# A change to a kernel

A Trainium2 kernel in Tile for eight cores. Each change is traced through the code before it is run; then its result is given, and at the end why.

## The inputs

From the reference program:

~~~python
kernel_name = 'mk_decoder_preln_d1_seqx_r4_3774bc'
~~~

The reference program's inputs, by name, type and shape, before any split over the cores:

~~~text
x: bfloat16 [4, 512, 512]
ctx_1024: bfloat16 [4, 512, 256]
L0_attn_w_qkv: bfloat16 [512, 1536]
L0_attn_w_o: bfloat16 [512, 512]
L0_xattn_in_proj_w: bfloat16 [512, 256]
L0_xattn_conv_w: bfloat16 [512, 4]
L0_xattn_conv_b: bfloat16 [512]
L0_xattn_x_proj_w: bfloat16 [48, 512]
L0_xattn_dt_proj_w: bfloat16 [512, 16]
L0_xattn_dt_proj_b: bfloat16 [512]
L0_xattn_A_log: bfloat16 [512, 16]
L0_xattn_D: bfloat16 [512]
L0_ffn_w_fc: bfloat16 [2048, 512]
L0_ffn_w_proj: bfloat16 [512, 2048]
~~~

## The kernel

This version passes the check below.

~~~python
import functools
from contextlib import ExitStack
import ml_dtypes
import numpy as np
from concourse import bass, mybir
from concourse.libnrt import (
    PhysicalAddress,
    get_dma_mask_from_physical,
    logical_to_physical_core_id,
)
from concourse.kernels.custom_comms.operand import DstId, remote_transfer
from concourse.kernels.custom_comms.subchip_allgather import plan
AF = mybir.ActivationFunctionType
ALU = mybir.AluOpType
AX = mybir.AxisListType
F32 = mybir.dt.float32
BF16 = mybir.dt.bfloat16
NODE = 128
def input_shard_spec():
    batch = ("core_a", "core_b")
    chip = ("core_a", "core_b", "hbm")
    return {
        "x": (batch, None, None),
        "ctx_1024": (batch, None, None),
        "L0_xattn_dt_proj_w": ("hbm", None),
        "L0_xattn_dt_proj_b": ("hbm",),
        "L0_xattn_A_log": ("hbm", None),
        "L0_xattn_D": ("hbm",),
        "L0_ffn_w_fc": (chip, None),
        "L0_ffn_w_proj": (None, chip),
    }
def _tables():
    P = 128
    perm = np.zeros((P, P), np.float32)
    for c in range(P):
        d = c % 32
        if d < 16:
            perm[c + 16, c] = -1.0
        else:
            perm[c - 16, c] = 1.0
    k = np.arange(P)[:, None]
    q = np.arange(P)[None, :]
    mask = np.where(k <= q, 0.0, -1e30).astype(np.float32)
    inv = (1.0 / 10000.0 ** (np.arange(0, 32, 2, dtype=np.float32) / np.float32(32))).astype(np.float32)
    t = np.arange(512, dtype=np.float32)
    fr = (t[None, :] * inv[np.arange(P) % 16][:, None]).astype(np.float32)
    return np.concatenate([perm, mask, np.cos(fr), np.sin(fr)], axis=1).astype(ml_dtypes.bfloat16)
def kernel(tc, ins, outs):
    nc = tc.nc
    out = outs[0]
    with ExitStack() as es:
        sb = es.enter_context(tc.sbuf_pool(name="sb", bufs=1))
        wk = es.enter_context(tc.sbuf_pool(name="wk", bufs=3))
        ps = es.enter_context(tc.psum_pool(name="ps", bufs=2))
        dr = es.enter_context(tc.tile_pool(name="dr", bufs=1, space=bass.MemoryType.DRAM))
        share = {"cbc": "sA", "cenT": "sA2", "cen": "sA", "dB": "sB", "hT": "sB", "dg": "sD", "qk": "sD", "xin": "sE",
                 "w_mine": "sE", "x_t": "sF", "tern": "sF", "ctx_t": "sG", "on": "sG", "inw": "sH", "otT": "sH",
                 "inT": "sJ", "xhT": "sJ", "scr": "sK", "u": "sL", "sg": "sL", "qpad": "sM", "x2s": "sM"}
        def S(shape, dt, name):
            return sb.tile(shape, dt, name=name, tag=share.get(name, name))
        def PT(shape, dt, tag, bufs):
            return ps.tile(shape, dt, name=tag, tag=tag, bufs=bufs)
        def misc(shape, dt=F32):
            return PT(shape, dt, "misc", 2)
        v, a, g, t = nc.vector, nc.scalar, nc.gpsimd, nc.tensor
        wsum_all = S([16, 8, 2], F32, "wsum_all")
        w_all = S([128, 8, 2048], BF16, "w_all")
        ot_all = S([128, 2, 2, 256], BF16, "ot_all")
        g_all = S([128, 2, 2, 256], BF16, "g_all")
        o_all = dr.tile([2, 128, 7, 512], BF16, name="o_all")
        chip = [list(range(8))]
        cc = es.enter_context(tc.collective(
            replica_groups=chip, shared_outs=[wsum_all[:], w_all[:], ot_all[:], g_all[:], o_all[:]], sems=8))
        E = mybir.EngineType
        ident = S([128, 128], BF16, "ident")
        ones = S([128, 128], BF16, "ones")
        qpad = S([128, 2, 4, 512], BF16, "qpad")
        with tc.manual_schedule(engines={E.DVE, E.Pool}):
            v.memset(ones[:], 1.0)
            g.affine_select(ident[:], ones[:], [[-1, 128]], ALU.is_equal, 0.0, base=0, channel_multiplier=1)
            g.memset(qpad[:].rearrange("p a b c -> p (a b c)").bitcast(F32), 0.0)
        pid = nc.partition_id()
        half = pid % 2
        ctx_t = S([128, 4, 256], BF16, "ctx_t")
        x_t = S([128, 4, 512], BF16, "x_t")
        wfc = S([128, 2, 512], BF16, "wfc")
        wpj = S([128, 4, 256], BF16, "wpj")
        wq = S([128, 4, 3, 256], BF16, "wq")
        tb = S([128, 1280], BF16, "tb")
        wo = S([128, 4, 512], BF16, "wo")
        xown = S([128, 2, 512], BF16, "xown")
        dvec = S([128, 2], BF16, "dvec")
        inw = S([128, 4, 256], BF16, "inw")
        convw = S([128, 4, 4], BF16, "convw")
        convb = S([128, 4], BF16, "convb")
        xpw = S([48, 512], BF16, "xpw")
        dtw = S([128, 2, 16], BF16, "dtw")
        dtb = S([128, 2], BF16, "dtb")
        alog = S([128, 2, 16], BF16, "alog")
        tabs = nc.inline_tensor(_tables(), "rope_tables")
        with tc.manual_schedule(engines={E.SP, E.Activation}):
            ld, lda = nc.sync.dma_start, nc.scalar.dma_start
            ld(out=ctx_t[:], in_=ins["ctx_1024"][0].rearrange("(t p) d -> p t d", p=128))
            ld(out=x_t[:], in_=ins["x"][0].rearrange("(t p) d -> p t d", p=128))
            ld(out=wfc[:], in_=ins["L0_ffn_w_fc"][:, :].rearrange("(t p) d -> p t d", p=128))
            ld(out=wpj[:], in_=ins["L0_ffn_w_proj"][:, :].rearrange("(t p) d -> p t d", p=128))
            wqv = ins["L0_attn_w_qkv"][:, :].rearrange("(k p) (t c) -> p k t c", p=128, t=3)
            for i in range(3):
                ld(out=wq[:, :, i, :], in_=wqv[:, :, i, bass.ds(half * 256, 256)])
            ld(out=tb[:], in_=tabs[:, :])
            ld(out=wo[:], in_=ins["L0_attn_w_o"][:, :].rearrange("(t p) d -> p t d", p=128))
            ld(out=xown[:], in_=ins["x"][0].rearrange("(s t p) d -> p s t d", p=128, s=2)[:, bass.ds(half, 1), :, :].squeeze(1))
            ld(out=dvec[:], in_=ins["L0_xattn_D"][:].rearrange("(t p) -> p t", p=128))
            lda(out=inw[:], in_=ins["L0_xattn_in_proj_w"][:, :].rearrange("(t p) d -> p t d", p=128))
            lda(out=convw[:], in_=ins["L0_xattn_conv_w"][:, :].rearrange("(t p) k -> p t k", p=128))
            a.preload_act_table(AF.Silu)
            lda(out=convb[:], in_=ins["L0_xattn_conv_b"][:].rearrange("(t p) -> p t", p=128))
            lda(out=xpw[:], in_=ins["L0_xattn_x_proj_w"][:, :])
            lda(out=dtw[:], in_=ins["L0_xattn_dt_proj_w"][:, :].rearrange("(t p) k -> p t k", p=128))
            g.dma_start(out=dtb[:], in_=ins["L0_xattn_dt_proj_b"][:].rearrange("(t p) -> p t", p=128))
            g.dma_start(out=alog[:], in_=ins["L0_xattn_A_log"][:, :].rearrange("(t p) k -> p t k", p=128))
        perm, maskt, cs = tb[:, 0:128], tb[:, 128:256], tb[:, 256:1280].rearrange("p (s c) -> p s c", s=2)
        warm = S([128, 512], BF16, "warm")
        ones16 = S([128, 128], F32, "ones16")
        phalf = S([128, 4], F32, "phalf")
        xin = S([128, 4, 516], BF16, "xin")
        dtb32 = S([128, 2], F32, "dtb32")
        convb32 = S([128, 4], F32, "convb32")
        ctxT = S([128, 2, 512], BF16, "ctxT")
        inT = S([128, 2, 512], BF16, "inT")
        dg = S([128, 16, 128], BF16, "dg")
        u = S([128, 4, 512], BF16, "u")
        xpT = S([128, 4, 48], BF16, "xpT")
        dtT = S([16, 2, 128], BF16, "dtT")
        csb = S([48, 512], BF16, "csb")
        bT = S([128, 4, 16], BF16, "bT")
        dB = S([128, 16, 4, 128], BF16, "dB")
        delta = S([128, 2, 512], F32, "delta")
        uown = S([128, 2, 512], BF16, "uown")
        negA = S([128, 2, 16], F32, "negA")
        duT = S([128, 2, 4, 128], BF16, "duT")
        cbc = S([128, 16, 512], BF16, "cbc")
        st6 = S([128, 4, 6], F32, "st6")
        mv = S([128, 4, 2], F32, "mv")
        wabs = S([128, 2], F32, "wabs")
        scr = S([128, 1024], BF16, "scr")
        vaug = S([128, 4, 8, 33], BF16, "vaug")
        wsum = S([16, 2], F32, "wsum")
        rs = S([128, 4], F32, "rs")
        nb = S([128, 4], F32, "nb")
        xn = S([128, 4, 512], BF16, "xn")
        def rsqrt(dst, src, eps, scale=1.0):
            n = dst.shape[1]
            ve = wk.tile([128, 4], F32, name="ve")
            g.tensor_scalar(ve[:, 0:n], src, scale, eps, ALU.mult, ALU.add)
            g.tensor_tensor(dst, ve[:, 0:n], phalf[:, 0:n], ALU.pow)
        xnT = S([128, 4, 512], BF16, "xnT")
        qk = S([128, 2, 2, 512], BF16, "qk")
        on = S([128, 4, 256], BF16, "on")
        rec = S([128, 4, 4, 2], F32, "rec")
        otT = S([128, 2, 512], BF16, "otT")
        sg = S([128, 2, 2, 512], BF16, "sg")
        szt, gt = sg[:, 0, :, :], sg[:, 1, :, :]
        yd = S([128, 512], BF16, "yd")
        diagD = S([128, 2, 128], BF16, "diagD")
        gam = S([128, 2], F32, "gam")
        thr = S([128, 2], F32, "thr")
        nthr = S([128, 2], F32, "nthr")
        w_mine = S([128, 2048], BF16, "w_mine")
        dummy = S([128, 2], BF16, "dummy")
        tern = S([128, 2, 2, 1024], BF16, "tern")
        cdr = dr.tile([16, 512], BF16, name="cdr")
        def pair_exchange(src, dst, part, sem):
            runs = len(src)
            for arm in tc.SwitchCoreId([E.Pool], n=NODE):
                me = plan(2, arm.node_id_4 & 1)[arm.pa.phys]
                tr = []
                for to, w in enumerate(me.writes):
                    pa = PhysicalAddress.from_phys(w.dst)
                    eng = [e_ for e_ in range(16) if w.engines >> e_ & 1]
                    per = len(eng) // runs
                    for q_ in range(runs):
                        tr.append(remote_transfer(
                            dst_ids=[DstId(rid=pa.rid, pnc=pa.pnc)],
                            dma_engine_mask=sum(1 << e_ for e_ in eng[q_ * per:(q_ + 1) * per]),
                            remote_sem=sem.sem,
                            src=src[q_][:, to * 256:(to + 1) * 256],
                            dst=part(me.rank, q_),
                        ))
                cc.remote_dma_fused(tr)
            cc.wait_inc(sem, 16, acquire=dst, expected_ns=2500)
        cw = convw[:].rearrange("p t k -> p (t k)")
        def inproj(e):
            p = misc([128, 512])
            for d in range(2):
                t.matmul(p[:], inT[:, d, e * 128:(e + 1) * 128], ctxT[:, d, :], start=d == 0, stop=d == 1)
            v.tensor_copy(xin[:, e, 4:516], p[:])
        def conv(e):
            p2 = PT([128, 512], F32, "dbu", 2)
            for k in range(4):
                t.matmul(p2[:], dg[:, e * 4 + k, :], xin[:, e, 1 + k:513 + k], start=k == 0, stop=k == 3)
            a.activation(u[:, e, :], p2[:], AF.Silu, bias=convb32[:, e:e + 1])
        def xdbl(e):
            t.matmul(pd[:], xpT[:, e, :], u[:, e, :], start=e == 0, stop=e == 3)
        def bn(i):
            v.bn_stats(st6[:, i, :], x_t[:, i, :])
            v.bn_aggr(mv[:, i, :], st6[:, i, :])
        def xn_transpose(d):
            p = PT([128, 4, 128], BF16, "st", 3)
            for i in range(4):
                t.transpose(p[:, i, :], xn[:, i, d * 128:(d + 1) * 128], ident[:])
            a.copy(xnT[:, d, :], p[:])
        def weight_abs(j, w):
            a.activation(scr[:], w[:].rearrange("p t d -> p (t d)"), AF.Abs, accum_out=wabs[:, j:j + 1])
        def weight_sums():
            p = PT([16, 2], F32, "st", 3)
            t.matmul(p[:], ones16[:, 0:16], wabs[:], start=True, stop=True)
            v.tensor_copy(wsum[:], p[:])
            cc.remote_dma_broadcast_einops(wsum_all[:], wsum[:], remote_sem=cc.sems[0], repeat="R p f -> S p R f")
            cc.wait_inc(cc.sems[0], 16, acquire=[wsum_all[:]])
        def weight_scale():
            p = PT([128, 16], F32, "dbu", 2)
            t.matmul(p[:], ones16[0:16, :], wsum_all[:].rearrange("p r f -> p (r f)"), start=True, stop=True)
            v.tensor_reduce(gam[:], p[:].rearrange("p (r f) -> p f r", f=2), AX.X, ALU.add)
            v.tensor_scalar(gam[:], gam[:], 1.0 / (16.0 * 1048576.0), None, ALU.mult)
            v.tensor_scalar(thr[:], gam[:], 1e-6, 0.5, ALU.add, ALU.mult)
            v.tensor_scalar(nthr[:], gam[:], 1e-6, -0.5, ALU.add, ALU.mult)
        def weight_signs(j, w):
            wf = w[:].rearrange("p t d -> p (t d)")
            v.tensor_scalar(tern[:, j, 0, :], wf, thr[:, j:j + 1], None, ALU.is_gt)
            v.tensor_scalar(tern[:, j, 1, :], wf, nthr[:, j:j + 1], -1.0, ALU.is_lt, ALU.mult)
        def weight_transpose(j, r):
            p = PT([128, 4, 128], F32, "st", 3)
            for c in range(4):
                if j == 0:
                    k, i = 2 * r + c // 2, c % 2
                    off = i * 512 + k * 128
                else:
                    off = c * 256 + r * 128
                for s in range(2):
                    t.matmul(p[:, c, :], tern[:, j, s, off:off + 128], ident[:], start=s == 0, stop=s == 1)
            a.copy(w_mine[:, j * 1024 + r * 512:j * 1024 + (r + 1) * 512], p[:].rearrange("p c h -> p (c h)"))
        def weight_gather():
            cc.remote_dma_broadcast_einops(w_all[:], w_mine[:], remote_sem=cc.sems[1], repeat="R p f -> S p R f")
            cc.wait_inc(cc.sems[1], 16, acquire=[w_all[:]])
        units = [(0, 0), (1, 0), (0, 1), (1, 1)]
        raws, rcs = {}, {}
        def qk_mm(i):
            j, m = units[i]
            p = PT([128, 512], F32, "st", 3)
            for d in range(4):
                t.matmul(p[:], wq[:, d, j, m * 128:(m + 1) * 128], xnT[:, d, :], start=d == 0, stop=d == 3)
            raws[i] = wk.tile([128, 512], BF16, name="raw", tag="w1", bufs=2)
            a.copy(raws[i][:], p[:])
        def qk_mul(i):
            rcs[i] = wk.tile([128, 2, 512], BF16, name="rc", tag="rc", bufs=2)
            v.tensor_tensor(rcs[i][:], raws[i][:].unsqueeze(1).to_broadcast([128, 2, 512]), cs, ALU.mult)
        def qk_rot(i):
            j, m = units[i]
            p = PT([128, 512], F32, "st", 3)
            t.matmul(p[:], ident[:], rcs[i][:, 0, :], start=True, stop=False)
            t.matmul(p[:], perm, rcs[i][:, 1, :], start=False, stop=True)
            a.copy(qk[:, j, m, :], p[:])
            if j == 0:
                for hh in range(4):
                    r_ = slice(32 * hh, 32 * hh + 32)
                    nc.sync.dma_start(out=qpad[r_, m, hh, :], in_=qk[r_, 0, m, :])
        def v_proj(i):
            p = misc([128, 256])
            for d in range(4):
                t.matmul(p[:], xnT[:, d, i * 128:(i + 1) * 128], wq[:, d, 2, :], start=d == 0, stop=d == 3)
            a.copy(vaug[:, i, :, 0:32], p[:].rearrange("p (h c) -> p h c", h=8))
        groups = ([(0, 0)], [(0, 1), (0, 3)], [(1, 0)], [(1, 1), (1, 3)], [(0, 2), (1, 2)])
        pt = {}
        def scores(hh, gi):
            p = PT([128, 512], F32, "st", 3)
            e_ = wk.tile([128, 512], BF16, name="pt", bufs=7)
            c0 = 0
            for m, j in groups[gi]:
                n_ = 512 - 128 * j
                t.matmul(p[:, c0:c0 + n_], qk[:, 1, m, j * 128:(j + 1) * 128], qpad[:, m, hh, j * 128:512],
                         start=True, stop=False, skip_group_check=True)
                t.matmul(p[:, c0:c0 + 128], ident[:], maskt, start=False, stop=True, skip_group_check=True)
                pt[hh, m, j] = e_[:, c0:c0 + n_]
                c0 += n_
            a.activation(e_[:], p[:], AF.Exp, scale=float(1.0 / np.sqrt(32.0)))
        def attend(hh):
            po = misc([128, 4, 2, 33])
            for m in range(2):
                for i in range(4):
                    for j in range(i + 1):
                        t.matmul(po[:, i, m, :], pt[hh, m, j][:, (i - j) * 128:(i - j + 1) * 128], vaug[:, j, m * 4 + hh, :],
                                 start=j == 0, stop=j == i)
            v.reciprocal(rec[:, hh, :, :], po[:, :, :, 32])
            v.tensor_tensor(on[:].rearrange("p i (m h c) -> p i m h c", m=2, h=4)[:, :, :, hh, :], po[:, :, :, 0:32],
                            rec[:, hh, :, :].unsqueeze(3).to_broadcast([128, 4, 2, 32]), ALU.mult)
        def o_transpose(m):
            p = misc([128, 4, 128], BF16)
            for i in range(4):
                t.transpose(p[:, i, :], on[:, i, m * 128:(m + 1) * 128], ident[:])
            a.copy(otT[:, m, :], p[:])
        def o_exchange():
            pair_exchange([otT[:, 0, :], otT[:, 1, :]], [ot_all[:]], lambda r, q_: ot_all[:, r, q_, :], cc.sems[2])
        x1, zn = {}, {}
        def x1_mm(i):
            p = PT([128, 512], F32, "st", 3)
            t.matmul(p[:], ident[:], xown[:, i, :], start=True, stop=False)
            for s_ in range(2):
                for m in range(2):
                    t.matmul(p[:], ot_all[:, s_, m, i * 128:(i + 1) * 128], wo[:, 2 * s_ + m, :],
                             start=False, stop=(s_ + m) == 2)
            x1[i] = p
        def z_stats(i):
            s6 = wk.tile([128, 6], F32, name="s6")
            m2 = wk.tile([128, 2], F32, name="m2")
            v.bn_stats(s6[:], x1[i][:])
            v.bn_aggr(m2[:], s6[:])
            rz = wk.tile([128, 1], F32, name="rz")
            rsqrt(rz[:], m2[:, 1:2], 1e-5)
            nz = wk.tile([128, 1], F32, name="nz")
            g.tensor_scalar(nz[:], m2[:, 0:1], rz[:], -1.0, ALU.mult, ALU.mult)
            zn[i] = rz, nz
        def z_silu(i):
            rz, nz = zn[i]
            zh = wk.tile([128, 512], BF16, name="zh", tag="w1", bufs=2)
            th = wk.tile([128, 512], BF16, name="th", tag="w2", bufs=2)
            a.activation(zh[:], x1[i][:], AF.Identity, bias=nz[:], scale=rz[:])
            a.activation(th[:], zh[:], AF.Tanh, scale=0.5)
            v.scalar_tensor_tensor(szt[:, i, :], th[:], 1.0, zh[:], ALU.add, ALU.mult)
        def g_exchange(e):
            pair_exchange([gt[:, e, :]], [g_all[:, :, e, :]], lambda r, q_: g_all[:, r, e, :], cc.sems[3 + e])
        def gate0():
            v.tensor_tensor(gt[:, 0, :], yd[:], szt[:, 0, :], ALU.mult)
            g_exchange(0)
        dAs, pbs, prs, yps = {}, {}, {}, {}
        def scan_decay(k):
            e, n = divmod(k, 16)
            dAs[k] = wk.tile([128, 512], F32, name="dA", bufs=4)
            a.activation(dAs[k][:], delta[:, e, :], AF.Exp, scale=negA[:, e, n:n + 1])
        def scan_input(k):
            e, n = divmod(k, 16)
            pbs[k] = PT([128, 512], F32, "dbu", 2)
            for c in range(4):
                t.matmul(pbs[k][:, c * 128:(c + 1) * 128], duT[:, e, c, :], dB[:, n, c, :], start=True, stop=True)
        def scan(k, on_vector):
            n = k % 16
            h = wk.tile([128, 512], BF16, name="h", bufs=6)
            v.tensor_tensor_scan(h[:], dAs[k][:], pbs[k][:], 0.0, ALU.mult, ALU.add)
            prs[k] = wk.tile([128, 512], BF16, name="pr", bufs=4)
            (v if on_vector else g).tensor_tensor(prs[k][:], h[:], cbc[:, n, :], ALU.mult)
        def scan_out(k):
            e, n = divmod(k, 16)
            if n == 0:
                yps[e] = PT([128, 512], F32, "y", 1)
                t.matmul(yps[e][:], diagD[:, e, :], uown[:, e, :], start=True, stop=False)
            t.matmul(yps[e][:], ident[:], prs[k][:], start=False, stop=n == 15)
            if k == 15:
                v.tensor_scalar(yd[:], yps[0][:], 0.5, None, ALU.mult)
        def build_dB(i, eng):
            b_ = bT[:, :, 2 * i:2 * i + 2].rearrange("p c n -> p n c").unsqueeze(3).to_broadcast([128, 2, 4, 128])
            if eng is g:
                g.affine_select(dB[:, 2 * i:2 * i + 2, :, :], b_, [[0, 2], [0, 4], [-1, 128]], ALU.is_equal, 0.0,
                                base=0, channel_multiplier=1)
            else:
                v.tensor_tensor(dB[:, 2 * i:2 * i + 2, :, :], ident[:].unsqueeze(1).unsqueeze(1).to_broadcast([128, 2, 4, 128]),
                                b_, ALU.mult)
        with tc.manual_schedule(engines={E.PE, E.Activation, E.DVE, E.Pool}):
            v.memset(warm[:], 0.0)
            v.memset(ones16[:], 1.0)
            v.memset(phalf[:], -0.5)
            v.memset(xin[:, :, 0:4], 0.0)
            v.memset(vaug[:, :, :, 32:33], 1.0)
            p = PT([128, 512], F32, "st", 3)
            for i in range(8):
                t.matmul(p[:], warm[:, 0:128], warm[:], start=True, stop=True)
            for src, dst in ((ctx_t, ctxT), (inw, inT)):
                for d in range(2):
                    p = misc([128, 512], BF16)
                    for l in range(4):
                        t.transpose(p[:, l * 128:(l + 1) * 128], src[:, l, d * 128:(d + 1) * 128], ident[:])
                    if d == 0:
                        v.tensor_copy(dst[:, d, :], p[:])
                    else:
                        a.copy(dst[:, d, :], p[:])
            for e in range(4):
                g.affine_select(dg[:, 4 * e:4 * e + 4, :], cw[:, 4 * e:4 * e + 4].unsqueeze(2).to_broadcast([128, 4, 128]),
                                [[0, 4], [-1, 128]], ALU.is_equal, 0.0, base=0, channel_multiplier=1)
            pd = PT([48, 512], F32, "y", 1)
            inproj(0)
            inproj(1)
            weight_abs(0, wfc)
            weight_abs(1, wpj)
            v.tensor_copy(convb32[:], convb[:])
            conv(0)
            v.tensor_copy(dtb32[:], dtb[:])
            bn(0)
            inproj(2)
            p = PT([128, 4, 48], BF16, "st", 3)
            for e in range(4):
                t.transpose(p[:, e, :], xpw[:, e * 128:(e + 1) * 128], ident[0:48, 0:48])
            p2 = PT([16, 2, 128], BF16, "st", 3)
            for e in range(2):
                t.transpose(p2[:, e, :], dtw[:, e, :], ident[:])
            weight_sums()
            conv(1)
            bn(1)
            inproj(3)
            conv(2)
            bn(2)
            conv(3)
            v.tensor_copy(xpT[:], p[:])
            v.tensor_copy(dtT[:], p2[:])
            bn(3)
            rsqrt(rs[:], mv[:, :, 1], 1e-5)
            weight_scale()
            for e in range(3):
                xdbl(e)
            a.preload_act_table_set("natural_log_exp_and_others")
            xdbl(3)
            v.tensor_copy(csb[:], pd[:])
            nc.sync.dma_start(out=cdr[:, :], in_=csb[32:48, :])
            for n0, n1 in ((0, 2), (2, 6), (6, 11), (11, 16)):
                nc.sync.dma_start(out=cbc[:, n0:n1, :].rearrange("p n l -> p (n l)"),
                                  in_=cdr[n0:n1, :].rearrange("n l -> (n l)").partition_broadcast(128))
            v.scalar_tensor_tensor(nb[:], mv[:, :, 0], -1.0, rs[:], ALU.mult, ALU.mult)
            for i in range(2):
                v.tensor_scalar(xn[:, i, :], x_t[:, i, :], rs[:, i:i + 1], nb[:, i:i + 1], ALU.mult, ALU.add)
            a.activation(negA[:], alog[:], AF.Exp)
            pdt = []
            for e in range(2):
                p = misc([128, 512])
                t.matmul(p[:], dtT[:, e, :], csb[0:16, :], start=True, stop=True)
                pdt.append(p)
            p = PT([128, 4, 16], F32, "dbu", 2)
            for c in range(4):
                for e in range(4):
                    t.matmul(p[:, c, :], u[:, e, c * 128:(c + 1) * 128], xpT[:, e, 16:32], start=e == 0, stop=e == 3)
            m40 = [wk.tile([128, 512], F32, name="m40", tag="f2", bufs=2) for _ in range(2)]
            v.tensor_scalar(m40[0][:], pdt[0][:], dtb32[:, 0:1], 40.0, ALU.add, ALU.min)
            v.tensor_copy(bT[:], p[:])
            v.tensor_scalar(m40[1][:], pdt[1][:], dtb32[:, 1:2], 40.0, ALU.add, ALU.min)
            for i in range(2, 4):
                v.tensor_scalar(xn[:, i, :], x_t[:, i, :], rs[:, i:i + 1], nb[:, i:i + 1], ALU.mult, ALU.add)
            v.tensor_scalar(negA[:], negA[:], -1.0, None, ALU.mult)
            v.tensor_copy(uown[:], u[:, bass.ds(half * 2, 2), :])
            a.activation(m40[0][:], m40[0][:], AF.Exp)
            a.activation(m40[0][:], m40[0][:], AF.Ln, bias=1.0)
            a.activation(m40[1][:], m40[1][:], AF.Exp)
            a.activation(m40[1][:], m40[1][:], AF.Ln, bias=1.0)
            xn_transpose(0)
            for i in range(4):
                build_dB(i, g)
            for e in range(2):
                v.scalar_tensor_tensor(delta[:, e, :], pdt[e][:], dtb32[:, e:e + 1], m40[e][:], ALU.add, ALU.max)
                du = wk.tile([128, 512], BF16, name="du", tag="w2", bufs=2)
                v.tensor_tensor(du[:], delta[:, e, :], uown[:, e, :], ALU.mult)
                p = misc([128, 4, 128], BF16)
                for c in range(4):
                    t.transpose(p[:, c, :], du[:, c * 128:(c + 1) * 128], ident[:])
                if e == 0:
                    scan_decay(0)
                a.copy(duT[:, e, :, :], p[:])
                if e == 0:
                    scan_input(0)
                    scan_decay(1)
            for i in range(4, 8):
                build_dB(i, g)
            for e in range(2):
                g.affine_select(diagD[:, e, :], dvec[:, e:e + 1].to_broadcast([128, 128]),
                                [[-1, 128]], ALU.is_equal, 0.0, base=0, channel_multiplier=1)
        work = {0: [lambda: xn_transpose(1), lambda: xn_transpose(2), lambda: xn_transpose(3), lambda: qk_mm(0), lambda: qk_mm(1)], 1: [lambda: qk_mul(0)],
                2: [lambda: qk_mul(1), lambda: qk_rot(0), lambda: qk_mm(2)],
                3: [lambda: qk_rot(1), lambda: qk_mm(3)],
                4: [lambda: qk_mul(2), lambda: v_proj(0), lambda: weight_signs(0, wfc)],
                5: [lambda: qk_mul(3), lambda: qk_rot(2), lambda: v_proj(1), lambda: weight_signs(1, wpj)],
                6: [lambda: qk_rot(3), lambda: v_proj(2), lambda: v_proj(3)],
                10: [weight_gather],
                21: [lambda: attend(3), lambda: o_transpose(0), lambda: o_transpose(1)],
                23: [o_exchange, lambda: a.activation(dummy[:, 0:1], rec[:, 3, 0, 0:1], AF.Tanh)],
                26: [lambda: x1_mm(0), lambda: x1_mm(1), lambda: z_stats(0), lambda: z_stats(1)],
                28: [lambda: z_silu(0), lambda: z_silu(1)],
                30: [gate0]}
        for hh in range(4):
            for gi in range(5):
                at = 6 + (hh * 5 + gi) * 3 // 4
                work.setdefault(at, []).append(lambda hh=hh, gi=gi: scores(hh, gi))
                if gi == 1 and hh > 0:
                    work[at].append(lambda hh=hh: attend(hh - 1))
        for j in range(4):
            work.setdefault(5 + j, []).append(lambda j=j: weight_transpose(j // 2, j % 2))
        for k in range(32):
            if k < 31:
                scan_input(k + 1)
            scan(k, k in (1, 3, 31))
            if k < 30:
                scan_decay(k + 2)
            if k >= 2:
                scan_out(k - 2)
            for step in work.get(k, []):
                step()
        ob = S([128, 2, 512], BF16, "ob")
        def to_rank0(n, i, c0, c1):
            sem = cc.sems[5 + n]
            for arm in tc.SwitchCoreId([E.Pool], n=2 * NODE):
                def phys(r):
                    return logical_to_physical_core_id(arm.logical - arm.logical % 8 + r, arm.node_id_4, trn_type="TRN2")
                r, first = arm.logical % 8, phys(0)
                mask = [get_dma_mask_from_physical(phys(s), first) for s in range(8)]
                pa = PhysicalAddress.from_phys(first)
                if r == 0:
                    cc.wait_inc(sem, sum(bin(m_).count("1") for m_ in mask[1:]), acquire=[o_all[i, :, :, c0:c1]])
                else:
                    cc.remote_dma_fused([remote_transfer(
                        dst_ids=[DstId(rid=pa.rid, pnc=pa.pnc)], dma_engine_mask=mask[r], remote_sem=sem.sem,
                        src=ob[:, i, c0:c1], dst=o_all[i, :, r - 1, c0:c1])])
            rows = out[:, :, :].rearrange("b s d -> (b s) d").rearrange("(r t p) d -> t p r d", r=8, t=2, p=128)[i][:, :, c0:c1]
            with tc.If(pid == 0):
                nc.sync.dma_start(out=rows[:, 0, :], in_=ob[:, i, c0:c1])
                nc.sync.dma_start(out=rows[:, 1:8, :], in_=o_all[i, :, :, c0:c1])
        xhT = S([128, 4, 256], BF16, "xhT")
        CLIP = (128.0 - 1e-6) / 128.0
        hT = S([128, 2, 2048], BF16, "hT")
        x2s = S([128, 2, 512], F32, "x2s")
        cenT = S([128, 2, 16, 128], BF16, "cenT")
        cen = S([128, 2, 2048], BF16, "cen")
        xf, xh, sc, lim, mu, mm, ex, rhs_ = {}, {}, {}, {}, {}, {}, {}, {}
        def small(name, n=1):
            return wk.tile([128, n], F32, name=name)
        def x2_mm(i):
            p = x1[i]
            for e in range(2):
                for s_ in range(2):
                    c = (2 * s_ + e) * 128
                    t.matmul(p[:, c:c + 128], g_all[:, s_, e, i * 128:(i + 1) * 128], ident[:],
                             start=False, stop=True, skip_group_check=True)
        def x_stats(i):
            s6, m2 = small("s6", 6), small("m2", 2)
            v.bn_stats(s6[:], x1[i][:])
            v.bn_aggr(m2[:], s6[:])
            xf[i] = wk.tile([128, 512], BF16, name="xf", tag="w2", bufs=2)
            a.activation(xf[i][:], x1[i][:], AF.Identity, bias=m2[:, 0:1], scale=-1.0)
            rz, sc[i] = small("rz"), small("sc")
            rsqrt(rz[:], m2[:, 1:2], 1e-11, 1.0 + 1e-6)
            g.tensor_scalar(sc[i][:], rz[:], gam[:, 0:1], -1.0, ALU.mult, ALU.mult)
        def x_clip(i):
            top, hi, lo = small("top"), small("hi"), small("lo")
            v.tensor_reduce(top[:], xf[i][:], AX.X, ALU.max, apply_absolute_value=True)
            v.tensor_scalar(hi[:], top[:], CLIP, None, ALU.mult)
            v.tensor_scalar(lo[:], top[:], -CLIP, None, ALU.mult)
            xh[i] = wk.tile([128, 512], BF16, name="xh", tag="w1", bufs=2)
            v.tensor_scalar(xh[i][:], xf[i][:], hi[:], lo[:], ALU.min, ALU.max)
        def x_transpose(i):
            p = misc([128, 4, 128], BF16)
            for d in range(4):
                t.transpose(p[:, d, :], xh[i][:, d * 128:(d + 1) * 128], ident[:])
            a.copy(xhT[:, :, i * 128:(i + 1) * 128], p[:])
        csw = wk.tile([128, 512], F32, name="csw", tag="f2", bufs=2)
        csp = PT([128, 512], F32, "st", 3)
        def w_col_sums(k0, k1):
            for k in range(k0, k1):
                o_ = 1024 + (k % 2) * 512
                t.matmul(csp[:], ones[:], w_all[:, k // 2, o_:o_ + 512], start=k == 0, stop=k == 15)
        def ffn1(i, q_):
            if q_ == 0:
                mm[i] = small("hsum", 4), small("hsq", 4)
                ex[i] = wk.tile([128, 2, 512], BF16, name="ex", bufs=2)
            p = PT([128, 512], F32, "dbu", 2)
            for d in range(4):
                t.matmul(p[:], xhT[:, d, i * 128:(i + 1) * 128], w_all[:, 2 * q_:2 * q_ + 2, d * 256:(d + 1) * 256],
                         start=d == 0, stop=d == 3)
            hv = hT[:, i, q_ * 512:(q_ + 1) * 512]
            a.activation(hv, p[:], AF.Gelu, scale=sc[i][:], accum_out=mm[i][0][:, q_:q_ + 1])
        def h_extremes(i, q_):
            hv = hT[:, i, q_ * 512:(q_ + 1) * 512]
            for mi, op in enumerate((ALU.max, ALU.min)):
                v.tensor_tensor(ex[i][:, mi, :], hT[:, i, 0:512] if q_ == 1 else ex[i][:, mi, :], hv, op)
        def h_squares(i, c):
            a.activation(scr[:, 0:512], hT[:, i, c * 512:(c + 1) * 512], AF.Square, accum_out=mm[i][1][:, c:c + 1])
        def h_stats(i):
            fo = wk.tile([128, 2, 256], BF16, name="fo", bufs=1)
            m, e2 = small("mean"), small("e2", 2)
            v.tensor_reduce(m[:], mm[i][0][:], AX.X, ALU.add)
            for mi, op in enumerate((ALU.max, ALU.min)):
                v.tensor_tensor(fo[:, mi, :], ex[i][:, mi, 0:256], ex[i][:, mi, 256:512], op)
            v.tensor_scalar(m[:], m[:], 1.0 / 2048, None, ALU.mult)
            for mi, op in enumerate((ALU.max, ALU.min)):
                v.tensor_reduce(e2[:, mi:mi + 1], fo[:, mi, :], AX.X, op)
            b1, g1, hi, lo = small("b1"), small("g1"), small("hi"), small("lo")
            v.tensor_scalar(b1[:], e2[:, 1:2], -1.0, m[:], ALU.mult, ALU.add)
            v.scalar_tensor_tensor(g1[:], e2[:, 0:1], m[:], b1[:], ALU.subtract, ALU.max)
            v.tensor_scalar(hi[:], g1[:], CLIP, m[:], ALU.mult, ALU.add)
            v.tensor_scalar(lo[:], g1[:], -CLIP, m[:], ALU.mult, ALU.add)
            lim[i] = m, hi, lo
        def h_clip(i, c):
            m, hi, lo = lim[i]
            o_ = slice(c * 1024, (c + 1) * 1024)
            v.tensor_scalar(cen[:, i, o_], hT[:, i, o_], hi[:], lo[:], ALU.min, ALU.max)
        def h_var(i):
            m = lim[i][0]
            ss, msq, var, rhs_[i] = small("ss"), small("msq"), small("var"), small("rh")
            v.tensor_reduce(ss[:], mm[i][1][:], AX.X, ALU.add)
            v.tensor_tensor(msq[:], m[:], m[:], ALU.mult)
            v.scalar_tensor_tensor(var[:], ss[:], 1.0 / 2048, msq[:], ALU.mult, ALU.subtract)
            rsqrt(rhs_[i][:], var[:], 1e-6)
        def h_scale(i):
            m, rh, nmr = lim[i][0], rhs_[i], small("nmr")
            v.tensor_scalar(rh[:], rh[:], gam[:, 1:2], None, ALU.mult)
            v.tensor_scalar(nmr[:], m[:], rh[:], -1.0, ALU.mult, ALU.mult)
            v.scalar_tensor_tensor(x2s[:, i, :], csw[:], nmr[:], x1[i][:], ALU.mult, ALU.add)
        def h_transpose(i, q_):
            p = misc([128, 4, 128], BF16)
            for b in range(4):
                t.transpose(p[:, b, :], cen[:, i, q_ * 512 + b * 128:q_ * 512 + (b + 1) * 128], ident[:])
            a.copy(cenT[:, i, 4 * q_:4 * q_ + 4, :], p[:])
        def ffn2(i, n, c0, c1, po=None, ks=(0, 16)):
            if po is None:
                po = PT([128, 512], F32, "y", 1) if n % 2 else PT([128, 512], F32, "st", 3)
            for k in range(*ks):
                o_ = 1024 + (k % 2) * 512
                t.matmul(po[:, c0:c1], cenT[:, i, k, :], w_all[:, k // 2, o_ + c0:o_ + c1], start=k == 0, stop=k == 15)
            return po
        def ffn_out(po, i, n, c0, c1):
            v.scalar_tensor_tensor(ob[:, i, c0:c1], po[:, c0:c1], rhs_[i][:], x2s[:, i, c0:c1], ALU.mult, ALU.add)
            to_rank0(n, i, c0, c1)
        with tc.manual_schedule(engines={E.PE, E.Activation, E.DVE}):
            scan_out(30)
            scan_out(31)
            v.scalar_tensor_tensor(gt[:, 1, :], yps[1][:], 0.5, szt[:, 1, :], ALU.mult, ALU.mult)
            g_exchange(1)
            a.activation(dummy[:, 1:2], dAs[31][:, 0:1], AF.Gelu)
            w_col_sums(0, 8)
            x2_mm(0)
            x2_mm(1)
            w_col_sums(8, 16)
            x_stats(0)
            x_stats(1)
            x_clip(0)
            x_clip(1)
            warm_up = PT([128, 512], F32, "y", 1)
            def keep_warm(n):
                for _ in range(n):
                    t.matmul(warm_up[:], ones[:], w_all[:, 0, 0:512], start=True, stop=True)
            keep_warm(3)
            x_transpose(0)
            keep_warm(2)
            for q_ in range(4):
                ffn1(0, q_)
                if q_ == 0:
                    x_transpose(1)
                else:
                    h_extremes(0, q_)
            h_stats(0)
            h_clip(0, 0)
            h_clip(0, 1)
            for q_ in range(4):
                ffn1(1, q_)
                if q_ == 0:
                    a.copy(csw[:], csp[:])
                else:
                    h_extremes(1, q_)
                if q_ in (1, 2):
                    h_squares(0, q_ - 1)
            for q_ in range(4):
                h_transpose(0, q_)
            po = ffn2(0, 0, 0, 512, ks=(0, 12))
            for q_ in (2, 3):
                h_squares(0, q_)
            for q_ in range(3):
                h_squares(1, q_)
            h_stats(1)
            h_var(0)
            h_clip(1, 0)
            h_clip(1, 1)
            h_transpose(1, 0)
            h_transpose(1, 1)
            ffn2(0, 0, 0, 512, po, (12, 16))
            h_squares(1, 3)
            h_transpose(1, 2)
            h_transpose(1, 3)
            h_scale(0)
            ffn_out(po, 0, 0, 0, 512)
            h_var(1)
            h_scale(1)
            for n, c0 in ((1, 0), (2, 256)):
                po = ffn2(1, n, c0, c0 + 256)
                ffn_out(po, 1, n, c0, c0 + 256)
~~~

## The check

Each version is built for the chip and then run in the instruction-level simulator with its race detector on. The run must end, and the outputs must be finite and agree with the reference within bounds. A version can fail by a data race, a semaphore race, a deadlock, NaN or inf, wrong values, a read of memory that it has not written, or a refusal by the build. The simulator fills memory that was never written with NaN and refuses most reads of bytes that still belong to an earlier tile. Tile gives a tile its slot at its first write; tiles of one tag take their slots in the order in which the code first writes them, while other ready work may be reordered; a deadlock over slots is found when the kernel is built. The race detector takes semaphore waits and drains, with what follows from them, as order. Queue order serves between TensorE's matmuls and transposes, except in the row-tile case below; on another engine it does not order a compute instruction's write after an earlier compute instruction's read, whatever the distance. It also counts as data races, when nothing orders them, two engines on one PSUM bank and 32-partition quadrant, reads included; two matmuls from different row tiles of one tiling mode into one bank and quadrant; and two Pool instructions in which different Q7 cores both read or both write the same 16 partitions, the cores being counted from each operand's start partition. A wait on an engine's compute instruction covers its earlier compute instructions. Most reads of SBUF or PSUM bytes last written under another tensor's name are refused, padding included.

## Change 1, to the kernel above

~~~diff
--- before.py
+++ after.py
@@ -205,11 +205,15 @@
         def bn(i):
             v.bn_stats(st6[:, i, :], x_t[:, i, :])
             v.bn_aggr(mv[:, i, :], st6[:, i, :])
-        def xn_transpose(d):
-            p = PT([128, 4, 128], BF16, "st", 3)
-            for i in range(4):
-                t.transpose(p[:, i, :], xn[:, i, d * 128:(d + 1) * 128], ident[:])
-            a.copy(xnT[:, d, :], p[:])
+        xps = {}
+        def xn_transpose(i, eng):
+            xps[i] = PT([128, 4, 128], BF16, "st", 3)
+            for d in range(4):
+                t.transpose(xps[i][:, d, :], xn[:, i, d * 128:(d + 1) * 128], ident[:])
+            if eng is not None:
+                xn_evac(i, eng)
+        def xn_evac(i, eng):
+            (eng.copy if eng is a else eng.tensor_copy)(xnT[:, :, i * 128:(i + 1) * 128], xps[i][:])
         def weight_abs(j, w):
             a.activation(scr[:], w[:].rearrange("p t d -> p (t d)"), AF.Abs, accum_out=wabs[:, j:j + 1])
         def weight_sums():
@@ -221,10 +225,11 @@
         def weight_scale():
             p = PT([128, 16], F32, "dbu", 2)
             t.matmul(p[:], ones16[0:16, :], wsum_all[:].rearrange("p r f -> p (r f)"), start=True, stop=True)
-            v.tensor_reduce(gam[:], p[:].rearrange("p (r f) -> p f r", f=2), AX.X, ALU.add)
-            v.tensor_scalar(gam[:], gam[:], 1.0 / (16.0 * 1048576.0), None, ALU.mult)
-            v.tensor_scalar(thr[:], gam[:], 1e-6, 0.5, ALU.add, ALU.mult)
-            v.tensor_scalar(nthr[:], gam[:], 1e-6, -0.5, ALU.add, ALU.mult)
+            return iter([
+                lambda: v.tensor_reduce(gam[:], p[:].rearrange("p (r f) -> p f r", f=2), AX.X, ALU.add),
+                lambda: v.tensor_scalar(gam[:], gam[:], 1.0 / (16.0 * 1048576.0), None, ALU.mult),
+                lambda: v.tensor_scalar(thr[:], gam[:], 1e-6, 0.5, ALU.add, ALU.mult),
+                lambda: v.tensor_scalar(nthr[:], gam[:], 1e-6, -0.5, ALU.add, ALU.mult)])
         def weight_signs(j, w):
             wf = w[:].rearrange("p t d -> p (t d)")
             v.tensor_scalar(tern[:, j, 0, :], wf, thr[:, j:j + 1], None, ALU.is_gt)
@@ -250,7 +255,9 @@
             p = PT([128, 512], F32, "st", 3)
             for d in range(4):
                 t.matmul(p[:], wq[:, d, j, m * 128:(m + 1) * 128], xnT[:, d, :], start=d == 0, stop=d == 3)
-            raws[i] = wk.tile([128, 512], BF16, name="raw", tag="w1", bufs=2)
+            raws[i] = p
+        def qk_evac(i):
+            p, raws[i] = raws[i], wk.tile([128, 512], BF16, name="raw", tag="w1", bufs=2)
             a.copy(raws[i][:], p[:])
         def qk_mul(i):
             rcs[i] = wk.tile([128, 2, 512], BF16, name="rc", tag="rc", bufs=2)
@@ -375,57 +382,61 @@
                 t.matmul(p[:], warm[:, 0:128], warm[:], start=True, stop=True)
             for src, dst in ((ctx_t, ctxT), (inw, inT)):
                 for d in range(2):
-                    p = misc([128, 512], BF16)
+                    p = misc([128, 512], BF16) if dst is ctxT else PT([128, 512], BF16, "st", 3)
                     for l in range(4):
                         t.transpose(p[:, l * 128:(l + 1) * 128], src[:, l, d * 128:(d + 1) * 128], ident[:])
-                    if d == 0:
+                    if dst is ctxT and d == 1:
+                        a.copy(dst[:, d, :], p[:])
+                    else:
                         v.tensor_copy(dst[:, d, :], p[:])
-                    else:
-                        a.copy(dst[:, d, :], p[:])
             for e in range(4):
                 g.affine_select(dg[:, 4 * e:4 * e + 4, :], cw[:, 4 * e:4 * e + 4].unsqueeze(2).to_broadcast([128, 4, 128]),
                                 [[0, 4], [-1, 128]], ALU.is_equal, 0.0, base=0, channel_multiplier=1)
             pd = PT([48, 512], F32, "y", 1)
+            bn(0)
             inproj(0)
             inproj(1)
             weight_abs(0, wfc)
             weight_abs(1, wpj)
             v.tensor_copy(convb32[:], convb[:])
             conv(0)
+            bn(1)
+            inproj(2)
+            weight_sums()
+            bn(2)
+            conv(1)
+            inproj(3)
             v.tensor_copy(dtb32[:], dtb[:])
-            bn(0)
-            inproj(2)
+            conv(2)
             p = PT([128, 4, 48], BF16, "st", 3)
             for e in range(4):
                 t.transpose(p[:, e, :], xpw[:, e * 128:(e + 1) * 128], ident[0:48, 0:48])
             p2 = PT([16, 2, 128], BF16, "st", 3)
             for e in range(2):
                 t.transpose(p2[:, e, :], dtw[:, e, :], ident[:])
-            weight_sums()
-            conv(1)
-            bn(1)
-            inproj(3)
-            conv(2)
-            bn(2)
+            bn(3)
+            rsqrt(rs[:], mv[:, :, 1], 1e-5)
             conv(3)
             v.tensor_copy(xpT[:], p[:])
             v.tensor_copy(dtT[:], p2[:])
-            bn(3)
-            rsqrt(rs[:], mv[:, :, 1], 1e-5)
-            weight_scale()
             for e in range(3):
                 xdbl(e)
             a.preload_act_table_set("natural_log_exp_and_others")
+            a.activation(negA[:], alog[:], AF.Exp)
             xdbl(3)
+            def norm(i):
+                v.tensor_scalar(xn[:, i, :], x_t[:, i, :], rs[:, i:i + 1], nb[:, i:i + 1], ALU.mult, ALU.add)
+            v.scalar_tensor_tensor(nb[:], mv[:, :, 0], -1.0, rs[:], ALU.mult, ALU.mult)
+            for i in range(3):
+                norm(i)
+                xn_transpose(i, a if i < 2 else None)
             v.tensor_copy(csb[:], pd[:])
             nc.sync.dma_start(out=cdr[:, :], in_=csb[32:48, :])
             for n0, n1 in ((0, 2), (2, 6), (6, 11), (11, 16)):
                 nc.sync.dma_start(out=cbc[:, n0:n1, :].rearrange("p n l -> p (n l)"),
                                   in_=cdr[n0:n1, :].rearrange("n l -> (n l)").partition_broadcast(128))
-            v.scalar_tensor_tensor(nb[:], mv[:, :, 0], -1.0, rs[:], ALU.mult, ALU.mult)
-            for i in range(2):
-                v.tensor_scalar(xn[:, i, :], x_t[:, i, :], rs[:, i:i + 1], nb[:, i:i + 1], ALU.mult, ALU.add)
-            a.activation(negA[:], alog[:], AF.Exp)
+            norm(3)
+            v.tensor_copy(uown[:], u[:, bass.ds(half * 2, 2), :])
             pdt = []
             for e in range(2):
                 p = misc([128, 512])
@@ -435,48 +446,52 @@
             for c in range(4):
                 for e in range(4):
                     t.matmul(p[:, c, :], u[:, e, c * 128:(c + 1) * 128], xpT[:, e, 16:32], start=e == 0, stop=e == 3)
+            wsc = weight_scale()
             m40 = [wk.tile([128, 512], F32, name="m40", tag="f2", bufs=2) for _ in range(2)]
             v.tensor_scalar(m40[0][:], pdt[0][:], dtb32[:, 0:1], 40.0, ALU.add, ALU.min)
             v.tensor_copy(bT[:], p[:])
             v.tensor_scalar(m40[1][:], pdt[1][:], dtb32[:, 1:2], 40.0, ALU.add, ALU.min)
-            for i in range(2, 4):
-                v.tensor_scalar(xn[:, i, :], x_t[:, i, :], rs[:, i:i + 1], nb[:, i:i + 1], ALU.mult, ALU.add)
+            next(wsc)()
             v.tensor_scalar(negA[:], negA[:], -1.0, None, ALU.mult)
-            v.tensor_copy(uown[:], u[:, bass.ds(half * 2, 2), :])
-            a.activation(m40[0][:], m40[0][:], AF.Exp)
-            a.activation(m40[0][:], m40[0][:], AF.Ln, bias=1.0)
-            a.activation(m40[1][:], m40[1][:], AF.Exp)
-            a.activation(m40[1][:], m40[1][:], AF.Ln, bias=1.0)
-            xn_transpose(0)
+            for e in range(2):
+                a.activation(m40[e][:], m40[e][:], AF.Exp)
+                a.activation(m40[e][:], m40[e][:], AF.Ln, bias=1.0)
             for i in range(4):
                 build_dB(i, g)
+            xn_evac(2, v)
+            xn_transpose(3, None)
+            xn_evac(3, v)
             for e in range(2):
                 v.scalar_tensor_tensor(delta[:, e, :], pdt[e][:], dtb32[:, e:e + 1], m40[e][:], ALU.add, ALU.max)
+                next(wsc)()
                 du = wk.tile([128, 512], BF16, name="du", tag="w2", bufs=2)
                 v.tensor_tensor(du[:], delta[:, e, :], uown[:, e, :], ALU.mult)
                 p = misc([128, 4, 128], BF16)
+                if e == 0:
+                    scan_decay(0)
+                    qk_mm(0)
                 for c in range(4):
                     t.transpose(p[:, c, :], du[:, c * 128:(c + 1) * 128], ident[:])
-                if e == 0:
-                    scan_decay(0)
                 a.copy(duT[:, e, :, :], p[:])
                 if e == 0:
                     scan_input(0)
                     scan_decay(1)
-            for i in range(4, 8):
-                build_dB(i, g)
+                    qk_evac(0)
+                    scan_input(1)
+                    a.activation(dummy[:, 0:1], m40[1][:, 0:1], AF.Tanh)
             for e in range(2):
                 g.affine_select(diagD[:, e, :], dvec[:, e:e + 1].to_broadcast([128, 128]),
                                 [[-1, 128]], ALU.is_equal, 0.0, base=0, channel_multiplier=1)
-        work = {0: [lambda: xn_transpose(1), lambda: xn_transpose(2), lambda: xn_transpose(3), lambda: qk_mm(0), lambda: qk_mm(1)], 1: [lambda: qk_mul(0)],
-                2: [lambda: qk_mul(1), lambda: qk_rot(0), lambda: qk_mm(2)],
-                3: [lambda: qk_rot(1), lambda: qk_mm(3)],
+            next(wsc)()
+        work = {0: [lambda: qk_mul(0), lambda: build_dB(4, g), lambda: qk_mm(1), lambda: qk_evac(1), lambda: qk_rot(0)], 1: [lambda: qk_mul(1), lambda: build_dB(5, g)],
+                2: [lambda: qk_mm(2), lambda: qk_evac(2), lambda: qk_rot(1), lambda: build_dB(6, g)],
+                3: [lambda: qk_mm(3), lambda: qk_evac(3), lambda: build_dB(7, g)],
                 4: [lambda: qk_mul(2), lambda: v_proj(0), lambda: weight_signs(0, wfc)],
                 5: [lambda: qk_mul(3), lambda: qk_rot(2), lambda: v_proj(1), lambda: weight_signs(1, wpj)],
                 6: [lambda: qk_rot(3), lambda: v_proj(2), lambda: v_proj(3)],
                 10: [weight_gather],
                 21: [lambda: attend(3), lambda: o_transpose(0), lambda: o_transpose(1)],
-                23: [o_exchange, lambda: a.activation(dummy[:, 0:1], rec[:, 3, 0, 0:1], AF.Tanh)],
+                23: [o_exchange],
                 26: [lambda: x1_mm(0), lambda: x1_mm(1), lambda: z_stats(0), lambda: z_stats(1)],
                 28: [lambda: z_silu(0), lambda: z_silu(1)],
                 30: [gate0]}
@@ -489,10 +504,9 @@
         for j in range(4):
             work.setdefault(5 + j, []).append(lambda j=j: weight_transpose(j // 2, j % 2))
         for k in range(32):
-            if k < 31:
-                scan_input(k + 1)
             scan(k, k in (1, 3, 31))
             if k < 30:
+                scan_input(k + 2)
                 scan_decay(k + 2)
             if k >= 2:
                 scan_out(k - 2)
~~~

### Trace

1. Hunks in order.
 - `xn_transpose(i, eng)` now goes per token tile, and `xn_evac` writes `xnT[:, :, i*128:...]` (tag `st`).
 - `weight_scale` does its matmul (tag `dbu`) and returns an iterator of four DVE steps on `gam`, `thr`, `nthr`.
 - `qk_mm` is split from `qk_evac` (tags `st`, `w1`).
 - The `inw` transposes move from `misc` to `st`, both evacuated by DVE.
 - `bn`, `weight_sums`, `rsqrt`, `dtb32` and the `xpw`/`dtw` transposes move; `negA`'s Exp and `uown` move; `norm` is new.
 - In the `du` loop, `qk_mm(0)`, `scan_input(1)`, `qk_evac(0)` and a Tanh into `dummy` are added. The Tanh at 23 goes.
 - `build_dB(4..7)` moves into `work[0..3]`.
 - `scan_input(k + 2)` now follows `scan(k)`.

2. Layout of `xnT`. `xn[:, i, d*128:...]` is [128 tokens, 128 features], so the transpose puts features on partitions and tokens along `xps[i][:, d, :]`. `xnT[:, :, i*128:(i+1)*128]` is [128, 4, 128], which matches. For i=0, d=3, features 384..511 of tokens 0..127 go to `xnT[:, 3, 0:128]`, the same element as before. All i=0..3 are evacuated: 0 and 1 by ACT, 2 and 3 by DVE. Shapes and values agree.

3. Can the three `st` slots lock under the manual order? First writes: #1 warm, #2 and #3 `inw`, #4 `weight_sums`, #5 `xpT`'s source, #6 `dtT`'s source, #7..#10 `xn_transpose(0..3)`, #11 `qk_mm(0)`.
 - #4 takes the warm slot, whose last accessor is a matmul.
 - #5 and #6 need the two `inw` copies, early on DVE.
 - #7 needs the `wsum` copy; #8 and #9 need the `xpT` and `dtT` copies, which DVE issues before `nb`.
 - #10 needs ACT's copy of #7. ACT has only the preload and `negA` in front of it after the last Silu.
 - #11 needs ACT's copy of #8.
 - `qk_mm(1)` (#12) needs `xn_evac(2, v)`.

 Each release stands earlier on its engine than anything that waits for the later tile, so no cycle forms.

4. `xn_evac(3, v)` stands on DVE before `delta`: what must PE finish first? PE reaches `xn_transpose(3, None)` after `pdt`, the `bT` matmuls and `weight_scale`'s matmul. Those need `dtT`, `csb`, `u`, `xpT`, `ones16` and `wsum_all`. DVE issues `csb` and `norm(3)` before `xn_evac(2, v)`; Pool's `cc.wait_inc(cc.sems[0], 16, ...)` needs only `wsum`, copied by DVE before `bn(2)`. PE therefore arrives without needing anything later on DVE.

5. Pool order. The `dg` selects come first, then the broadcast and its wait, then `rsqrt(rs...)`. `wabs` comes from ACT before conv(0)'s Silu. Does any core's broadcast depend on another core's later work? `wsum` depends on local weights only, so every core sends before it waits. The semaphore still receives one broadcast per core and is waited on for 16 once; no semaphore count changes anywhere in the diff.

6. `misc`, two slots: `ctxT` d0 and d1, then inproj 0..3, `pdt[0]`, `pdt[1]`, then the two `du` transposes. The e=0 transpose tile needs `pdt[0]` freed by `delta[:, 0]`, which is before `du` on DVE. The e=1 tile needs `delta[:, 1]`, also earlier than its `du`. PE between them runs `scan_input(0)` and `scan_input(1)`; these are examined next.

7. `dbu`, two slots: conv(0..3), the `bT` tile, `weight_scale`, `pbs[0]`, `pbs[1]`. `pbs[0]` takes the slot freed by `v.tensor_copy(bT[:], p[:])`. `pbs[1]` needs `weight_scale`'s tile released, whose only reader is the first lambda, the `tensor_reduce`. That is run by `next(wsc)()` before `negA`'s negation, ahead of `delta`, so the held bank is free. In the loop, k=0: `scan(0)` reads `pbs[0]`, then `scan_input(2)` reuses it. At k=15, `scan_input(17)` follows `scan(15)`; at k=29, `scan_input(31)` is the last. 0 and 1 from the preamble plus 2..31 make 32.

8. Is the iterator run to its end, and are `thr` and `nthr` written before `weight_signs`? The calls are one, two in the e loop, and one after `diagD`: four for four lambdas, in order `gam` sum, scale, `thr`, `nthr`. `weight_signs` first runs at work 4. The lambda's `p` is `weight_scale`'s own local, so `bT` still reads the outer `p`. Likewise `inproj`, `conv` and `qk_mm` bind a local `p`, so `xpT` and `duT` copy the intended tiles.

9. `build_dB` late: `scan_input(0)` and `(1)` read n=0 and n=1, built by `build_dB(0, g)`. The first late entry is n=8, read by `scan_input(8)` at k=6; it is built by `build_dB(4, g)` in `work[0]`. n=14 is built at work 3 and read at k=12. For e=1 the rows are reused. Each write is issued in code before its reader, so Tile records the dependency. On Pool these selects start at partition 0 on inputs and output, so cores keep their own partitions.

10. `w1`: raw 0 in the preamble, raw 1 at work 0, raw 2 at work 2 after `qk_mul(0)`, raw 3 at work 3 after `qk_mul(1)`. `rc`: rc 2 at work 4 comes after `qk_rot(0)`, rc 3 at work 5 after `qk_rot(1)` at work 2. These close.

11. Shared SBUF tags. `qk` takes `dg`'s slot: last `dg` read is conv(3), first `qk` write is `qk_rot(0)` at work 0. `tern` takes `x_t`'s: last read `norm(3)`, first write work 4. `sg` takes `u`'s, whose last reads are the `bT` matmuls and `uown`, long before `z_silu`.

12. New operands. DVE copies of bf16 PSUM to SBUF are legal: the Trainium skill's PSUM page allows reads of any dtype, and each tile is padded to its own bank. The added Tanh reads `m40[1][:, 0:1]`, written by ACT's Exp and Ln before it, and writes `dummy`, which nobody reads; DVE's later `delta[:, 1]` only reads `m40[1]`. `negA`'s Exp still precedes its negation, which precedes `scan_decay(0)`. `dA` has four slots: 0 and 1, then k+2 after `scan(k)`.

13. Weighing. No reordered read precedes its write, all four slot rings turn without a cycle, and semaphores are untouched. The riskiest new access is `scan_input(1)` onto the bank that `weight_scale` holds with a deferred reader; the early `next(wsc)()` closes it. Next is `xnT` written by two engines in strips, which Tile orders before `qk_mm(0)`. The forecast is a pass.

Verdict before the run: it passes the check (chance of passing: 88 in 100).

### Result

The version passed the check.

## Why change 1 passed

A near version read memory that it had not written, or went out of bounds:

~~~text
concourse.bass_interp.WorkerFailure: Worker process crashed during simulation: 1 (exit code 1), 2 (exit code 1), 4 (exit code 1), 5 (exit code 1)
Worker 1 raised RuntimeError: Attempt to read data for sbuf tensor xnT_196 (id: 58) accessed memory that's uninitialized
(The other workers' errors are in this exception's `raised`, and on stderr.)
~~~

From that version to this one (the hunks that bear on the fault; 8 others are left out):

~~~diff
--- before.py
+++ after.py
@@ -206,9 +206,13 @@
             v.bn_stats(st6[:, i, :], x_t[:, i, :])
             v.bn_aggr(mv[:, i, :], st6[:, i, :])
-        def xn_transpose(d):
-            p = PT([128, 4, 128], BF16, "st", 3)
-            for i in range(4):
-                t.transpose(p[:, i, :], xn[:, i, d * 128:(d + 1) * 128], ident[:])
-            a.copy(xnT[:, d, :], p[:])
+        xps = {}
+        def xn_transpose(i, eng):
+            xps[i] = PT([128, 4, 128], BF16, "st", 3)
+            for d in range(4):
+                t.transpose(xps[i][:, d, :], xn[:, i, d * 128:(d + 1) * 128], ident[:])
+            if eng is not None:
+                xn_evac(i, eng)
+        def xn_evac(i, eng):
+            (eng.copy if eng is a else eng.tensor_copy)(xnT[:, :, i * 128:(i + 1) * 128], xps[i][:])
         def weight_abs(j, w):
             a.activation(scr[:], w[:].rearrange("p t d -> p (t d)"), AF.Abs, accum_out=wabs[:, j:j + 1])
@@ -418,4 +425,10 @@
             a.activation(negA[:], alog[:], AF.Exp)
             xdbl(3)
+            def norm(i):
+                v.tensor_scalar(xn[:, i, :], x_t[:, i, :], rs[:, i:i + 1], nb[:, i:i + 1], ALU.mult, ALU.add)
+            v.scalar_tensor_tensor(nb[:], mv[:, :, 0], -1.0, rs[:], ALU.mult, ALU.mult)
+            for i in range(3):
+                norm(i)
+                xn_transpose(i, a if i < 2 else None)
             v.tensor_copy(csb[:], pd[:])
             nc.sync.dma_start(out=cdr[:, :], in_=csb[32:48, :])
@@ -447,29 +459,32 @@
             for i in range(4):
                 build_dB(i, g)
+            xn_evac(2, v)
+            xn_transpose(3, None)
+            xn_evac(3, v)
             for e in range(2):
                 v.scalar_tensor_tensor(delta[:, e, :], pdt[e][:], dtb32[:, e:e + 1], m40[e][:], ALU.add, ALU.max)
+                next(wsc)()
                 du = wk.tile([128, 512], BF16, name="du", tag="w2", bufs=2)
-                if e:
-                    norm(1)
                 v.tensor_tensor(du[:], delta[:, e, :], uown[:, e, :], ALU.mult)
                 p = misc([128, 4, 128], BF16)
+                if e == 0:
+                    scan_decay(0)
+                    qk_mm(0)
                 for c in range(4):
                     t.transpose(p[:, c, :], du[:, c * 128:(c + 1) * 128], ident[:])
-                if e == 0:
-                    scan_decay(0)
                 a.copy(duT[:, e, :, :], p[:])
                 if e == 0:
                     scan_input(0)
                     scan_decay(1)
+                    qk_evac(0)
+                    scan_input(1)
+                    a.activation(dummy[:, 0:1], m40[1][:, 0:1], AF.Tanh)
             for e in range(2):
                 g.affine_select(diagD[:, e, :], dvec[:, e:e + 1].to_broadcast([128, 128]),
                                 [[-1, 128]], ALU.is_equal, 0.0, base=0, channel_multiplier=1)
-            scan_input(1)
-            norm(2)
-            norm(3)
-            weight_scale()
-        work = {0: [lambda: build_dB(4, g), lambda: xn_transpose(1), lambda: xn_transpose(2), lambda: xn_transpose(3), lambda: qk_mm(0), lambda: qk_mm(1)], 1: [lambda: qk_mul(0), lambda: build_dB(5, g)],
-                2: [lambda: qk_mul(1), lambda: qk_rot(0), lambda: qk_mm(2), lambda: build_dB(6, g)],
-                3: [lambda: qk_rot(1), lambda: qk_mm(3), lambda: build_dB(7, g)],
+            next(wsc)()
+        work = {0: [lambda: qk_mul(0), lambda: build_dB(4, g), lambda: qk_mm(1), lambda: qk_evac(1), lambda: qk_rot(0)], 1: [lambda: qk_mul(1), lambda: build_dB(5, g)],
+                2: [lambda: qk_mm(2), lambda: qk_evac(2), lambda: qk_rot(1), lambda: build_dB(6, g)],
+                3: [lambda: qk_mm(3), lambda: qk_evac(3), lambda: build_dB(7, g)],
                 4: [lambda: qk_mul(2), lambda: v_proj(0), lambda: weight_signs(0, wfc)],
                 5: [lambda: qk_mul(3), lambda: qk_rot(2), lambda: v_proj(1), lambda: weight_signs(1, wpj)],
~~~

The riskiest place is coverage of `xnT`. `qk_mm` reads `xnT[:, d, :]` for d = 0..3, all 512 columns, so every block of 128 must be written first.

In this version `xn_evac` writes `xnT[:, :, i * 128:(i + 1) * 128]`, all four d at once. The loop `for i in range(3)` transposes tiles 0 to 2 on TensorE, has ACT evacuate 0 and 1, and leaves 2 unevacuated. `xn_evac(2, v)`, `xn_transpose(3, None)` and `xn_evac(3, v)` then finish it, all before `qk_mm(0)` in code order, so Tile records the dependency.

The near version kept `xn_transpose(d)`, where one call writes only `xnT[:, d, :]`. Its `work[0]` runs `xn_transpose(1)`, `(2)` and `(3)`, then `qk_mm(0)`; the printed hunks remove no `xn_transpose(0)` call, and this version has none of the old form to carry over. A call before the printed `norm(1)`, `norm(2)` and `norm(3)`, in a hunk left out, would have read strips of `xn` that were not yet written. So `xnT[:, 0, :]` was unwritten when the d = 0 matmul of `qk_mm(0)`, the first reader in code order, came to it, and the message names `xnT_196`. The deciding rule, that a matmul's read of unwritten SBUF is refused, comes from the message.

On a chip. No chip run of this version is shown, and a pass in the simulator leaves that open.

The trace in hindsight. The forecast was right. Step 2 decided it: "All i=0..3 are evacuated" is what the near version's old form lacked for d = 0. Steps 4 and 5 are false on one point: "Pool's `cc.wait_inc(...)`" and "the broadcast and its wait, then `rsqrt(rs...)`" put a wait on the Pool queue. By default `cc.wait_inc` executes nothing and holds no engine; accesses to `wsum_all` wait, here `weight_scale`'s matmul. The no-cycle finding stands. Step 8 is wrong on one name: `conv` binds a local `p2`, not `p`; its conclusion holds, since the outer `p2` that `dtT` copies is left alone too. The slot orders of `st`, `misc` and `dbu`, the four iterator calls and the 32 scan inputs recount correctly. The pass settles the doubts over slots at the build, and those over early reads in the simulator only.

To carry over. When a transpose helper changes which axis one call covers, list every call with its index and check that together they write each block that the first whole-width reader takes.
